# A change to a kernel

A Trainium2 kernel in raw Bass. Each change is traced through the code before it is run; then its result is given, and at the end why.

## The inputs

The reference program's inputs, by name, type and shape:

~~~text
L0_attn_x: float32 [2, 1024, 128]
L0_attn_wq: float32 [16, 64, 128]
L0_attn_wk: float32 [16, 64, 128]
L0_attn_wv: float32 [16, 64, 128]
L0_attn_wo: float32 [128, 1024]
L0_ffn_Wqkv: float32 [6, 128, 3072]
L0_ffn_q_scale: float32 [6, 64]
L0_ffn_k_scale: float32 [6, 64]
L0_ffn_Wo: float32 [6, 1024, 128]
L0_ffn_ln_g: float32 [6, 128]
L0_ffn_ln_b: float32 [6, 128]
L0_ffn_W1: float32 [6, 128, 682]
L0_ffn_b1: float32 [6, 682]
L0_ffn_W2: float32 [6, 341, 128]
L0_ffn_b2: float32 [6, 128]
L1_attn_norm_w: float32 [128]
L1_attn_Wq: float32 [128, 1024]
L1_attn_Wkv: float32 [128, 2048]
L1_attn_Wo: float32 [1024, 128]
L1_attn_q_gamma: float32 [16, 64]
L1_attn_k_gamma: float32 [16, 64]
L1_ffn_router_w: float32 [16, 128]
L1_ffn_bias: float32 [16]
L1_ffn_gate_w: float32 [16, 128, 128]
L1_ffn_up_w: float32 [16, 128, 128]
L1_ffn_down_w: float32 [16, 128, 128]
L1_ffn_sh_gate_w: float32 [128, 256]
L1_ffn_sh_up_w: float32 [128, 256]
L1_ffn_sh_down_w: float32 [256, 128]
~~~

## The kernel

This version passes the check below. Parts that the changes do not touch are left out, as marked.

~~~python
from contextlib import ExitStack
import numpy as np
import concourse.bass as bass
from concourse import mybir
from concourse.alu_op_type import AluOpType as ALU
F32 = mybir.dt.float32
BF16 = mybir.dt.bfloat16
ACT = mybir.ActivationFunctionType
AX = mybir.AxisListType
P = 128
B, S, D = 2, 1024, 128
N = B * S
NT = N // P
H, DH = 16, 64
PAIRS = H // 2
LAYERS = 6
WIN = 32
FFN_IN = int(D * 4 * 2 / 3)
FFN_PARTS = [(i * P, min(P, FFN_IN - i * P)) for i in range(-(-FFN_IN // P))]
NF = len(FFN_PARTS)
CH = 512
NCH = N // CH
E, F = 16, 128
NE = E + 2
GROUPS, TOP_GROUPS, TOP_K, ROUTE_SCALE = 4, 2, 4, 2.5
LN_EPS = 1e-5
RMS_EPS = float(np.finfo(np.float32).eps)
NEG = -1e30
# ... lines 29 to 35 stand in the diff
    shape[axis] = n
    return a.broadcast_to(shape)
class Chain:
    def __init__(self, engine, sem, start=0):
        self.engine, self.sem, self.start, self.count = engine, sem, start, 0
    def link(self, instruction):
        instruction.then_inc(self.sem, 1)
        self.count += 1
        self.engine.wait_ge(self.sem, self.start + self.count)
def start_semaphores(nc, m, sems):
    with nc.Block() as block:
        @block.gpsimd
        def _(pool):
            for i, sem in enumerate(sems):
                nc.gpsimd.memset(m.scratch[:, i:i + 1], 0.0).then_inc(sem, START)
class Memory:
    pass
def tensors(ctx, nc, prefix):
    def sb(name, shape, dt=F32):
        return ctx.enter_context(nc.sbuf_tensor(prefix + name, shape, dt))
    def ps(name, shape, dt=F32):
        return ctx.enter_context(nc.psum_tensor(prefix + name, shape, dt))
    def sem(name):
        return ctx.enter_context(nc.semaphore(prefix + name))
    return sb, ps, sem
def norm_statistics(nc, dve, link, x, stats, mv, count):
    for t in range(count):
        last = nc.vector.bn_stats(stats[:, t, :], x[:, t, :])
    link(last)
    for t in range(count):
        last = nc.vector.bn_aggr(mv[:, t, :], stats[:, t, :])
    link(last)
def load_and_norm(nc, m, d):
    with ExitStack() as ctx:
        sb, ps, sem = tensors(ctx, nc, "n0_")
# ... lines 71 to 78 left out
        x_in, const_in, pow_in, ready, dchain, rstd_ready, xn_ready, xnT_ps = map(sem, (
            "x_in", "const_in", "pow_in", "ready", "dchain", "rstd_ready", "xn_ready", "xnT_ps"))
        xT_ready, zeros = sem("xT_ready"), sem("zeros")
        block = ctx.enter_context(nc.Block())
        @block.sync
        def _(sp):
            sp.dma_start(m.x[:, :, :], d["x"].rearrange("(t p) d -> p t d", p=P)).then_inc(x_in, 16)
            sp.dma_start(m.ident[:, :], d["ident"]).then_inc(const_in, 16)
# ... lines 87 to 94 left out
        def _(pool):
            nc.gpsimd.memset(m.minus_half[:, :], -0.5).then_inc(ready, 1)
# ... lines 97 to 102 left out
            for b in range(B):
                nc.gpsimd.tensor_tensor(m.rot[:, b * 8:b * 8 + 8, :, :], m.rot_base[:, :, :, :],
                                        spread(m.rot_scale[:, :, :], 1, 8), ALU.mult).then_inc(zeros, 1)
            pool.wait_ge(dchain, 3)
            pool.wait_ge(ready, 1)
            nc.gpsimd.tensor_tensor(rstd[:, :], veps[:, :], m.minus_half[:, 0:NT], ALU.pow).then_inc(rstd_ready, 1)
        @block.vector
        def _(dve):
            chain = Chain(dve, dchain)
# ... lines 112 to 115 left out
            for t in range(NT):
                nc.vector.tensor_scalar(xn[:, t, :], m.x[:, t, :], mv[:, t, 0:1], rstd[:, t:t + 1],
                                        ALU.subtract, ALU.mult).then_inc(xn_ready, 1)
        @block.tensor
        def _(pe):
            pe.wait_ge(const_in, 6 * 16)
            for t in range(NT):
                pe.wait_ge(xn_ready, t + 1)
                nc.tensor.transpose(psT[:, t // 4, (t % 4) * P:(t % 4 + 1) * P], xn[:, t, :],
                                    m.ident[:, :]).then_inc(xnT_ps, 1)
        @block.scalar
        def _(act):
            act.wait_ge(const_in, 6 * 16)
            nc.scalar.activation(m.identb[:, :], m.ident[:, :], ACT.Copy).then_inc(xT_ready, 1)
            nc.scalar.activation(m.causal[:, :], causal[:, :], ACT.Copy).then_inc(xT_ready, 1)
            nc.scalar.activation(m.band[:, :, :], band[:, :, :], ACT.Copy).then_inc(xT_ready, 1)
# ... lines 132 to 137 left out
def causal_attention(nc, m, d):
    TB = S // P
    STEPS = [(b, qi, e) for b in range(B) for qi in range(TB) for e in range(2)]
    NS = len(STEPS)
# ... lines 142 to 148 left out
    with ExitStack() as ctx:
        sb, ps, sem = tensors(ctx, nc, "a0_")
        w = sb("w", [P, 3, P])
        wo = sb("wo", [P, D])
        QT = sb("QT", [P, N])
        KT = sb("KT", [P, N])
        V = sb("V", [P, NT, P])
        prob = sb("prob", [P, 4, S])
        probT = sb("probT", [P, 2, 2, TB, CH])
        OT = sb("OT", [P, CH])
# ... lines 159 to 161 left out
        psS = ps("psS", [P, 2, S])
        psT = ps("psT", [P, 2, BANK])
        psO = ps("psO", [P, BANK])
        psW = ps("psW", [P, BANK])
        names = ("w_in wo_in proj_ps q_ready k_ready v_ready s_ps max_done exp_done dchain norm_done t_ps "
                 "ev_act ev_dve pv_ps ot_ready wo_ps acc_done").split()
        (w_in, wo_in, proj_ps, q_ready, k_ready, v_ready, s_ps, max_done, exp_done, dchain, norm_done, t_ps,
         ev_act, ev_dve, pv_ps, ot_ready, wo_ps, acc_done) = sems = [sem(name) for name in names]
        start_semaphores(nc, m, sems)
        block = ctx.enter_context(nc.Block())
        def bank(n):
            return psS[:, (n % 4) // 2, ((n % 4) % 2) * BANK:((n % 4) % 2 + 1) * BANK]
        @block.sync
        def _(sp):
            with sp.Fori(0, PAIRS) as g:
                sp.wait_ge(proj_ps, START + g * 12)
                sp.dma_start(w[:, :, :], d["a_wqkv"][bass.ds(g, 1)].rearrange("g d x f -> (g d) x f")).then_inc(w_in, 16)
                sp.wait_ge(wo_ps, START + g * CHUNKS)
                sp.dma_start(wo[:, :], d["a_wo"][bass.ds(g, 1)].rearrange("g f d -> (g f) d")).then_inc(wo_in, 16)
        @block.tensor
        def _(pe):
            def scores(g, s):
                b, qi, e = STEPS[s]
                if s >= 2:
                    pe.wait_ge(exp_done, START + g * NS + s - 1)
                keys = (qi + 1) * P
                h = slice(64 * e, 64 * e + 64)
                for k in range(0, keys, BANK):
                    n = min(BANK, keys - k)
                    diagonal = k + n == keys
                    last = nc.tensor.matmul(psS[:, e, k:k + n], QT[h, b * S + qi * P:b * S + (qi + 1) * P],
                                            KT[h, b * S + k:b * S + k + n], start=True, stop=not diagonal)
                    if diagonal:
                        last = nc.tensor.matmul(psS[:, e, keys - P:keys], m.identb[:, :], m.causal[:, :],
                                                start=False, stop=True)
                last.then_inc(s_ps, 1)
            def transposes(g, s):
                pe.wait_ge(norm_done, START + g * NS + s + 1)
                for r in range(first_group[s], first_group[s + 1]):
                    _, k0, n = groups[r]
                    pe.wait_ge(ev_act if r % 2 == 0 else ev_dve, START + g * (NG // 2) + r // 2)
                    for j in range(n):
                        last = nc.tensor.transpose(psT[:, r % 2, j * P:(j + 1) * P],
                                                   prob[:, s % 4, (k0 + j) * P:(k0 + j + 1) * P], m.ident[:, :])
                    last.then_inc(t_ps, 1)
            def values(g, c):
                b, qc = c // 2, c % 2
                done = first_group[PER_CHUNK * (c + 1)]
                pe.wait_ge(ev_act, START + g * (NG // 2) + (done + 1) // 2)
                pe.wait_ge(ev_dve, START + g * (NG // 2) + done // 2)
                pe.wait_ge(ot_ready, START + g * CHUNKS + c)
                kts = 4 * (qc + 1)
                for kt in range(kts):
                    r0 = max(0, kt - 4 * qc) * P
                    for e in range(2):
                        last = nc.tensor.matmul(psO[64 * e:64 * e + 64, r0:CH], V[:, b * TB + kt, 64 * e:64 * e + 64],
                                                probT[:, c % 2, e, kt, r0:CH], start=kt == 0, stop=kt == kts - 1)
                last.then_inc(pv_ps, 1)
            def project(g, c):
                pe.wait_ge(ot_ready, START + g * CHUNKS + c + 1)
                pe.wait_ge(acc_done, START + g * CHUNKS + c)
                if c == 0:
                    pe.wait_ge(wo_in, START + (g + 1) * 16)
                nc.tensor.matmul(psW[:, :], wo[:, :], OT[:, :], start=True, stop=True).then_inc(wo_ps, 1)
# ... lines 226 to 299 left out
        def _(dve):
            def add_out(g, c):
                b, qc = c // 2, c % 2
                dve.wait_ge(wo_ps, START + g * CHUNKS + c + 1)
                cols = slice(b * S + qc * CH, b * S + (qc + 1) * CH)
                nc.vector.tensor_tensor(m.branchT[:, cols], m.branchT[:, cols], psW[:, :], ALU.add)\
                    .then_inc(acc_done, 1)
# ... lines 307 to 331 left out
def windowed_layers(nc, m, d):
    with ExitStack() as ctx:
        sb, ps, sem = tensors(ctx, nc, "b_")
# ... lines 335 to 340 left out
        k.KT = sb("KT", [P, 2, PAIRS, WIN + P])
# ... lines 342 to 363 left out
class WindowAttention:
# ... lines 365 to 368 left out
    def __init__(self, ctx, nc, k):
        sb, ps, sem = tensors(ctx, nc, "ba_")
        self.sems = [sem(name) for name in self.NAMES]
# ... lines 372 to 376 left out
    def emit(self, nc, m, d, k, layer):
        with ExitStack() as ctx:
            sb, ps, _ = tensors(ctx, nc, "bt_")
            W = H * DH
            xs = sb("xs", [P, 2, P])
            sq = sb("sq", [P, 2, W])
            t1 = sb("t1", [P, 2, W])
            t2 = sb("t2", [P, 2, W])
            ss = sb("ss", [P, 2, H])
            rn = sb("rn", [P, 2, H])
            hat = sb("hat", [P, 2, 2, W])
            QT = sb("QT", [P, PAIRS, P])
            win = sb("win", [P, 2, P // WIN, PAIRS * DH])
            sc = sb("sc", [P, W])
            prob = sb("prob", [P, PAIRS, 2, 2 * WIN])
# ... lines 392 to 396 left out
            OT = sb("OT", [P, PAIRS, P])
# ... lines 398 to 406 left out
            def turn(n, u, what, last):
# ... lines 408 to 410 left out
                half = (u + i) % 2
# ... lines 412 to 438 left out
            def _(pe):
                def project(n, u, what):
                    ps_, third, done = {"v": (psA, 2, s.v_ps), "k": (psB, 1, s.k_ps), "q": (psA, 0, s.q_ps)}[what]
                    if what == "v":
                        pe.wait_ge(s.xs_ready, START + layer * (NT + 1) + n + 1)
                        pe.wait_ge(s.sq_done, START + 2 * (base + n))
                        pe.wait_ge(s.rot_done, START + 2 * (base + n))
                    if what == "q":
                        pe.wait_ge(s.v_ready, START + base + n + 1)
                    for e in range(2):
                        last = nc.tensor.matmul(ps_[:, e * BANK:(e + 1) * BANK], xs[:, u, :],
                                                k.w_qkv[:, third * W + e * BANK:third * W + (e + 1) * BANK],
                                                start=True, stop=True)
                    last.then_inc(done, 1)
                def take_turn(n, u, what, last):
                    number, half, i, order = turn(n, u, what, last)
# ... lines 455 to 467 left out
                def scores(n, u):
# ... lines 469 to 487 left out
                def values(n, u):
                    pe.wait_ge(s.win_in[u], START + (base + n - u) * 80 + 160)
                    pe.wait_ge(s.sub_done, START + base + n + 1)
                    nc.tensor.matmul(psD[:, 0:1], m.identb[:, :], m.identb[:, 0:1], start=True, stop=True)
                    for hp in range(PAIRS):
                        for e in range(2):
                            for w in range(P // WIN):
                                c = e * BANK + hp * DH
                                last = nc.tensor.matmul(
                                    psD[WIN * w:WIN * (w + 1), c:c + DH],
                                    probT[64 * e:64 * e + 64, hp, WIN * w:WIN * (w + 1)],
                                    win[64 * e:64 * e + 64, u, w, hp * DH:(hp + 1) * DH],
                                    start=True, stop=True)
                    last.then_inc(s.o_ps, 1)
# ... lines 502 to 547 left out
            def _(act):
# ... lines 549 to 566 left out
                def turn_out(n, u, what, last, dst):
                    number, half, i, order = turn(n, u, what, last)
                    copy_out(number, half, dst)
                def exponential(n):
                    act.wait_ge(s.sub_done, START + base + n + 1)
                    act.wait_ge(s.sum_done, START + base + n)
                    nc.scalar.activation(prob[:, :, :, :].rearrange("p h e j -> p e h j"),
                                         sc[:, :].rearrange("p (e h j) -> p e h j", e=2, j=2 * WIN), ACT.Exp,
                                         scale=QK_SCALE)\
                        .then_inc(s.exp_done, 1)
# ... lines 577 to 609 left out
            def _(dve):
# ... lines 611 to 630 left out
                def norms(n, what, link):
                    x = {"k": 0, "q": 1}[what]
                    link(n, nc.vector.tensor_reduce(ss[:, x, :], sq[:, x, :].rearrange("p (h f) -> p h f", f=DH), AX.X, ALU.add))
                    nc.vector.tensor_scalar(ss[:, x, :], ss[:, x, :], 1e-24, None, ALU.max).then_inc(s.ss_done, 1)
# ... lines 635 to 639 left out
                def subtract_maximum(n, link):
                    dve.wait_ge(s.s_ps, START + base + n + 1)
                    scores = psD[:, :].rearrange("p (h j) -> p h j", j=2 * WIN)
# ... lines 643 to 646 left out
                def iteration(n, u, projecting, last):
                    counts = [0]
                    before = 5 + CPT * n - (2 if last else 0)
                    def link(_, ins):
                        ins.then_inc(s.dchain, 1)
                        counts[0] += 1
                        dve.wait_ge(s.dchain, START + layer * (CPT * NT) + before + counts[0])
# ... lines 654 to 673 left out
                    number, half, _, _ = turn(n, u, "w", last)
# ... lines 675 to 723 left out
class GatedFfn:
    NAMES = "xs_ready f_ps stat_done rstd_done xn_ready b_ps xnT_ready ga_ps gelu_done h_done y_ps y_done rot_done dchain".split()
    def __init__(self, ctx, nc, k):
        sb, ps, sem = tensors(ctx, nc, "bf_")
        self.sems = [sem(name) for name in self.NAMES]
        (self.xs_ready, self.f_ps, self.stat_done, self.rstd_done, self.xn_ready, self.b_ps, self.xnT_ready,
         self.ga_ps, self.gelu_done, self.h_done, self.y_ps, self.y_done, self.rot_done, self.dchain) = self.sems
    def emit(self, nc, m, d, k, layer):
        with ExitStack() as ctx:
# ... lines 733 to 816 left out
            def _(dve):
                def shift(c):
                    first = c * CH + 1
# ... lines 820 to 824 left out
                def norm(c):
                    chain = Chain(dve, s.dchain, START + layer * (2 * NCH) + 2 * c)
# ... lines 827 to 835 left out
                    nc.vector.tensor_tensor(veps[:, :], veps[:, :], mv[:, :, 1], ALU.add).then_inc(s.stat_done, 1)
# ... lines 837 to 847 left out
                for c in range(NCH):
# ... lines 849 to 852 left out
                    for i, (f0, width) in enumerate(FFN_PARTS):
                        n = c * NF + i
                        dve.wait_ge(s.gelu_done, START + g0 + n + 1)
                        nc.vector.scalar_tensor_tensor(out=h[0:width, c % 2, i, :], in0=psG[0:width, n % 2, 0, :],
                                                       scalar=k.cols[0:width, 3 + i:4 + i], in1=gel[0:width, n % 2, :],
                                                       op0=ALU.add, op1=ALU.mult).then_inc(s.h_done, 1)
                    dve.wait_ge(s.y_ps, START + c0 + c + 1)
                    cols = slice(1 + c * CH, 1 + (c + 1) * CH)
                    nc.vector.scalar_tensor_tensor(out=m.xa[:, cols], in0=psY[:, c % 2, :], scalar=b2,
                                                   in1=m.xb[:, cols], op0=ALU.add, op1=ALU.add).then_inc(s.y_done, 1)
            @block.gpsimd
            def _(pool):
                pool.wait_ge(k.ffn_in, START + (layer + 1) * 64)
                for b in range(B):
                    nc.gpsimd.tensor_tensor(m.rot[:, b * 8:b * 8 + 8, :, :], m.rot_base[:, :, :, :],
                                            spread(m.rot_scale[:, :, :], 1, 8), ALU.mult).then_inc(s.rot_done, 1)
# ... lines 869 to 872 left out
def second_norm(nc, m, d):
    with ExitStack() as ctx:
        sb, ps, sem = tensors(ctx, nc, "n1_")
# ... lines 876 to 903 left out
        psL = ps("psL", [P, NT, E])
        names = "in_ dchain x_ps x_ready stat_done pow_done xn_ready n_ps n_ready logits_ps score_done".split()
        in_, dchain, x_ps, x_ready, stat_done, pow_done, xn_ready, n_ps, n_ready, logits_ps, score_done = map(sem, names)
# ... lines 907 to 917 left out
        def _(pe):
            pe.wait_ge(dchain, 1)
            for t in range(NT):
                nc.tensor.transpose(psX[:, t // 4, (t % 4) * P:(t % 4 + 1) * P],
                                    m.branchT[:, t * P:(t + 1) * P], m.ident[:, :]).then_inc(x_ps, 1)
# ... lines 923 to 937 left out
        def _(act):
            act.wait_ge(in_, 64)
            for i in range(2 * NCH):
                act.wait_ge(n_ps, i + 1)
                cols = slice((i % NCH) * CH, (i % NCH + 1) * CH)
                if i < NCH:
                    nc.scalar.activation(m.xnT[:, cols], psN[:, i % 2, :], ACT.Copy).then_inc(n_ready, 1)
# ... lines 945 to 948 left out
            nc.scalar.activation(score[:, :, :], psL[:, :, :], ACT.Sigmoid).then_inc(score_done, 1)
        @block.gpsimd
        def _(pool):
            for i, out in enumerate((rstd, rrms)):
                pool.wait_ge(stat_done, i + 1)
                nc.gpsimd.tensor_tensor(out[:, :], eps_sum[:, :], m.minus_half[:, 0:NT], ALU.pow).then_inc(pow_done, 1)
        @block.vector
        def _(dve):
            chain = Chain(dve, dchain)
            v = nc.vector
            chain.link(v.tensor_tensor(m.branchT[:, :], m.branchT[:, :], m.xa[:, 1:1 + N], ALU.add))
            for c in range(NCH):
                dve.wait_ge(x_ps, T4 * (c + 1))
                tiles = slice(T4 * c, T4 * (c + 1))
# ... lines 963 to 966 left out
            v.tensor_scalar(eps_sum[:, :], mv[:, :, 1], LN_EPS, None, ALU.add).then_inc(stat_done, 1)
# ... lines 968 to 975 left out
            v.tensor_scalar(eps_sum[:, :], ms[:, :], 1.0 / D, RMS_EPS, ALU.mult, ALU.add).then_inc(stat_done, 1)
            dve.wait_ge(pow_done, 2)
            v.tensor_tensor(xr[:, :, :], xn[:, :, :], spread(rrms[:, :], 2, D), ALU.mult).then_inc(xn_ready, 1)
# ... lines 979 to 1004 left out
            flat = gsel[:, :, :].rearrange("p t g -> p (t g)"), gout[:, :, :].rearrange("p t g -> p (t g)")
            chain.link(v.tensor_tensor(by_group, s[:, :, :].rearrange("p t (g c) -> p (t g) c", g=GROUPS),
                                       spread(flat[0], 2, E // GROUPS), ALU.mult))
            chain.link(v.tensor_tensor(by_group, by_group, spread(flat[1], 2, E // GROUPS), ALU.add))
            ranks(masked[:, :, :], E)
            chain.link(v.tensor_scalar(masked[:, :, :], rank[:, :].rearrange("p (t i) -> p t i", i=E), float(TOP_K),
                                       None, ALU.is_lt))
            chain.link(v.tensor_tensor(masked[:, :, :], masked[:, :, :], score[:, :, :], ALU.mult))
            chain.link(v.tensor_reduce(wsum[:, :], masked[:, :, :], AX.X, ALU.add))
            chain.link(v.tensor_scalar(wsum[:, :], wsum[:, :], 1e-20, None, ALU.add))
            chain.link(v.reciprocal(wsum[:, :], wsum[:, :]))
            chain.link(v.tensor_scalar(wsum[:, :], wsum[:, :], ROUTE_SCALE, None, ALU.mult))
            v.tensor_tensor(m.combine[:, 0:E, :].rearrange("p e t -> p t e"), masked[:, :, :],
                            spread(wsum[:, :], 2, E), ALU.mult)
            v.memset(m.combine[:, E:NE, :], 1.0)
def capped_attention(nc, m, d):
    TB = S // P
    NS = B * TB * 2
# ... lines 1023 to 1030 stand in the diff
        raw = sb("raw", [P, NT, 3 * P])
        sq = sb("sq", [P, 4, 2 * P])
        ss = sb("ss", [P, NT, 4])
# ... lines 1034 to 1040 stand in the diff
        OT = sb("OT", [P, S])
        psS = ps("psS", [P, 2, S])
        psO = ps("psO", [P, S])
        psL = ps("psL", [P, BANK])
        psW = ps("psW", [P, BANK])
# ... lines 1046 to 1073 stand in the diff
                                            KT[h, b * S + kt * P:b * S + (kt + 1) * P],
                                            QT[h, b * S + c * BANK:b * S + (c + 1) * BANK], start=True, stop=True)
                last.then_inc(st_ps, 1)
            def values(g, j):
                b, kt = j // TB, j % TB
                pe.wait_ge(exp_done, START + g * NS + 2 * j + 2)
                if kt == 0:
                    pe.wait_ge(ot_ready, START + g * 2 * B + 2 * b)
                for c in range(2):
                    for e in range(2):
                        last = nc.tensor.matmul(psO[64 * e:64 * e + 64, c * BANK:(c + 1) * BANK],
                                                raw[:, b * TB + kt, 2 * P + 64 * e:2 * P + 64 * e + 64],
                                                prob[:, (2 * j + e) % 4, c * BANK:(c + 1) * BANK],
# ... lines 1087 to 1247 stand in the diff
        w_gu = sb("w_gu", [D, 2, 2, F])
        w_down = sb("w_down", [F, 2, D])
        weight = sb("weight", [P, 2, NT])
        sg = sb("sg", [F, 2, CH])
        hT = sb("hT", [F, 2, CH])
        psG = ps("psG", [P, 2, BANK])
        psU = ps("psU", [P, 2, BANK])
        psY = ps("psY", [P, 2, BANK])
        names = "w_in_even w_in_odd gu_ps silu_done h_done y_ps y_done weight_done out_done".split()
        w_in_even, w_in_odd, gu_ps, silu_done, h_done, y_ps, y_done, weight_done, out_done = sems = [sem(name) for name in names]
        start_semaphores(nc, m, sems)
        w_in = (w_in_even, w_in_odd)
        block = ctx.enter_context(nc.Block())
        PER = 2 * NCH
        @block.sync
        def _(sp):
            def load(i, u):
                e = 2 * i + u
                sp.dma_start(w_gu[:, u, :, :], d["e_gate_up"][bass.ds(e, 1)].rearrange("e d x f -> (e d) x f"))\
                    .then_inc(w_in[u], 16)
                sp.dma_start(w_down[:, u, :], d["e_down"][bass.ds(e, 1)].rearrange("e f d -> (e f) d"))\
                    .then_inc(w_in[u], 16)
# ... lines 1270 to 1281 left out
        def _(pe):
            def gate_up(i, c):
                u = c // NCH
                if c % NCH == 0:
                    pe.wait_ge(w_in[u], START + (i + 1) * 32)
# ... lines 1287 to 1312 left out
        def _(dve):
            v = nc.vector
            def add(i, c):
# ... lines 1316 to 1322 left out
            with dve.Fori(0, NE // 2) as i:
# ... lines 1324 to 1328 left out
                for c in range(PER):
# ... lines 1330 to 1332 left out
                    v.tensor_tensor(hT[:, c % 2, :], psU[:, c % 2, :], sg[:, c % 2, :], ALU.mult).then_inc(h_done, 1)
# ... lines 1334 to 1337 left out
    sb, _, _ = tensors(ctx, nc, "")
# ... lines 1339 to 1344 left out
    m.ident = sb("ident", [P, P])
# ... lines 1346 to 1349 left out
    m.ones = sb("ones", [P, P])
    m.minus_half = sb("minus_half", [P, 4 * NT])
# ... lines 1352 to 1354 left out
    m.xrT = m.xb[:, 1:]
# ... lines 1356 to 1358 left out
def shape_constants():
# ... lines 1360 to 1371 left out
    half = np.arange(0, DH, 2, dtype=np.float32)
# ... lines 1373 to 1377 left out
    scale = base[None, :].astype(np.float64) ** power[:, None]
# ... lines 1379 to 1387 left out
def laid_out(i):
    f = {k: np.asarray(v) for k, v in i.items()}
    def pairs(w):
        return w.reshape(D, PAIRS, P).transpose(1, 0, 2)
    a = {"x": f["L0_attn_x"].reshape(N, D)}
    qkv = [f[f"L0_attn_w{n}"].reshape(PAIRS, P, D).transpose(0, 2, 1) for n in "qkv"]
    a["a_wqkv"] = np.stack(qkv, axis=2)
    a["a_wo"] = f["L0_attn_wo"].reshape(D, PAIRS, P).transpose(1, 2, 0)
    def again(w):
        return np.concatenate([w, w[:1]])
    def swapped(s):
        return np.concatenate([s[:, DH // 2:], s[:, :DH // 2]], axis=1)
    qs, ks = f["L0_ffn_q_scale"], f["L0_ffn_k_scale"]
    a["rot_scale"] = again(np.stack([qs, swapped(qs), ks, swapped(ks)], axis=1))
    w = f["L0_ffn_Wqkv"].reshape(LAYERS, D, 3, PAIRS, 2, DH).transpose(0, 1, 2, 4, 3, 5)
    a["b_wqkv"] = again(w.reshape(LAYERS, D, 3 * H * DH))
    a["b_wo"] = again(f["L0_ffn_Wo"].reshape(LAYERS, PAIRS, P, D).transpose(0, 2, 1, 3))
    a["b_w1"] = f["L0_ffn_W1"]
    pad = NF * P - FFN_IN
    a["b_w2"] = np.pad(f["L0_ffn_W2"], ((0, 0), (0, pad), (0, 0))).reshape(LAYERS, NF, P, D).transpose(0, 2, 1, 3)
    b1 = np.pad(f["L0_ffn_b1"].reshape(LAYERS, 2, FFN_IN), ((0, 0), (0, 0), (0, pad))).reshape(LAYERS, 2 * NF, P)
# ... lines 1409 to 1418 stand in the diff
        return w.reshape(D, 2, F).transpose(1, 0, 2)
    a["e_gate_up"] = np.stack([np.concatenate([f["L1_ffn_gate_w"], halves(f["L1_ffn_sh_gate_w"])]),
                               np.concatenate([f["L1_ffn_up_w"], halves(f["L1_ffn_sh_up_w"])])], axis=2)
    a["e_down"] = np.concatenate([f["L1_ffn_down_w"], f["L1_ffn_sh_down_w"].reshape(2, F, D)])
    a.update(shape_constants())
    return {k: np.ascontiguousarray(v) for k, v in a.items()}
def build(nc, d, out):
    with ExitStack() as ctx:
        m = persistent(ctx, nc)
        load_and_norm(nc, m, d)
        causal_attention(nc, m, d)
        windowed_layers(nc, m, d)
        second_norm(nc, m, d)
        capped_attention(nc, m, d)
        experts(nc, m, d, out)
def kernel(**inputs):
    import concourse.bacc as bacc
    from concourse.bass_utils import run_bass_kernel_spmd
# ... lines 1437 to 1444 left out
~~~

## The check

Each version is built for the chip and then run in the instruction-level simulator with its race detector on. The run must end, and the outputs must be finite and agree with the reference within bounds. A version can fail by a data race, a semaphore race, a deadlock, NaN or inf, wrong values, a read of memory that it has not written, or a refusal by the build. The simulator fills memory that was never written with NaN and refuses most reads of bytes that still belong to an earlier tile.

## Change 1, to the kernel above

~~~diff
--- before.py
+++ after.py
@@ -29,7 +29,7 @@
 QK_SCALE = 8.0
 SOFTCLAMP = 50.0
 BANK = 512
-START = 1
+START = 4
 def spread(ap, axis, n):
     a = ap.unsqueeze(axis)
     shape = list(a.shape)
@@ -1023,8 +1023,8 @@
     NJ = NS // 2
     with ExitStack() as ctx:
         sb, ps, sem = tensors(ctx, nc, "c_")
-        gamma = sb("gamma", [P, PAIRS, 2])
-        factor = sb("factor", [P, PAIRS, 2])
+        gamma = sb("gamma", [P, PAIRS + 1, 2])
+        factor = sb("factor", [P, PAIRS + 1, 2])
         fac = sb("fac", [P, 2])
         w = sb("w", [P, 3 * P])
         wo = sb("wo", [P, D])
@@ -1034,7 +1034,7 @@
         rn = sb("rn", [P, NT, 4])
         QT = sb("QT", [P, N])
         KT = sb("KT", [P, N])
-        th = sb("th", [P, 3, S])
+        th = sb("th", [P, 4, S])
         prob = sb("prob", [P, 4, S])
         acc = sb("acc", [P, 2, S])
         rec = sb("rec", [P, 2, BANK])
@@ -1046,28 +1046,36 @@
         names = ("g_in w_in wo_in proj_ps raw_ready ss_done rn_done hat_done h_ps q_ready k_ready st_ps tanh_done "
                  "exp_done acc_done pv_ps sum_ps rec_done ot_ready wo_ps add_done dchain factor_done").split()
         (g_in, w_in, wo_in, proj_ps, raw_ready, ss_done, rn_done, hat_done, h_ps, q_ready, k_ready, st_ps, tanh_done,
-         exp_done, acc_done, pv_ps, sum_ps, rec_done, ot_ready, wo_ps, add_done, dchain, factor_done) = sems = [sem(name) for name in names]
+         exp_done, acc_done, pv_ps, sum_ps, rec_done, ot_ready, wo_ps, add_done, dchain, factor_done) = sems = \
+            [sem(name) for name in names]
         start_semaphores(nc, m, sems)
         block = ctx.enter_context(nc.Block())
-        def bank(n):
-            return psS[:, n // 2, (n % 2) * BANK:(n % 2 + 1) * BANK]
+        def prepared(g, b):
+            return 2 * g + 1 + b, (1 - b) * TB
+        EARLY = {2: [0], 3: [3], 4: [6]}
+        LATE = {2: [1, 2], 3: [4, 5], 4: [7]}
         @block.sync
         def _(sp):
             sp.dma_start(gamma[:, :, :], d["c_gamma"].rearrange("a p x -> p a x")).then_inc(g_in, 16)
+            sp.dma_start(w[:, :], d["c_wqkv"][0].rearrange("d x f -> d (x f)")).then_inc(w_in, 16)
             with sp.Fori(0, PAIRS) as g:
-                sp.wait_ge(proj_ps, START + g * NT)
-                sp.dma_start(w[:, :], d["c_wqkv"][bass.ds(g, 1)].rearrange("g d x f -> (g d) (x f)")).then_inc(w_in, 16)
                 sp.wait_ge(wo_ps, START + g * 2 * B)
                 sp.dma_start(wo[:, :], d["c_wo"][bass.ds(g, 1)].rearrange("g f d -> (g f) d")).then_inc(wo_in, 16)
+                sp.wait_ge(proj_ps, START + (g + 1) * NT)
+                sp.dma_start(w[:, :], d["c_wqkv"][bass.ds(g + 1, 1)].rearrange("g d x f -> (g d) (x f)"))\
+                    .then_inc(w_in, 16)
             sp.wait_ge(g_in, START + 16)
-            sp.wait_ge(w_in, START + PAIRS * 16)
+            sp.wait_ge(w_in, START + (PAIRS + 1) * 16)
             sp.wait_ge(wo_in, START + PAIRS * 16)
         @block.tensor
         def _(pe):
             def scores(g, s):
-                b, kt, e = s // (2 * TB), s // 2 % TB, s % 2
-                if s >= 2:
-                    pe.wait_ge(tanh_done, START + g * NS + s - 1)
+                b, kt, e = s % NS // (2 * TB), s // 2 % TB, s % 2
+                if s % (2 * TB) == 0:
+                    half = 2 * g + s // (2 * TB)
+                    pe.wait_ge(q_ready, START + 2 * half + 2)
+                    pe.wait_ge(k_ready, START + 2 * half + 1)
+                pe.wait_ge(tanh_done, START + g * NS + s - 1)
                 h = slice(64 * e, 64 * e + 64)
                 for c in range(2):
                     last = nc.tensor.matmul(psS[:, e, c * BANK:(c + 1) * BANK],
@@ -1087,161 +1095,221 @@
                                                 start=kt == 0, stop=kt == TB - 1)
                 last.then_inc(pv_ps, 1)
             def sums(g, b):
+                half, _ = prepared(g, b)
+                pe.wait_ge(k_ready, START + 2 * half + 2)
                 pe.wait_ge(acc_done, START + g * NS + (b + 1) * 2 * TB)
-                for c in range(2):
-                    pe.wait_ge(rec_done, START + g * 2 * B + 2 * b + c)
-                    if c == 0:
-                        pe.wait_ge(add_done, START + g * 2 * B + 2 * b)
+                for c, out in enumerate((psL, psW)):
                     for e in range(2):
-                        last = nc.tensor.matmul(psL[64 * e:64 * e + 64, :], m.ones[:, 0:64],
+                        last = nc.tensor.matmul(out[64 * e:64 * e + 64, :], m.ones[:, 0:64],
                                                 acc[:, e, c * BANK:(c + 1) * BANK], start=True, stop=True)
                     last.then_inc(sum_ps, 1)
-            def project(g, b):
-                pe.wait_ge(ot_ready, START + g * 2 * B + 2 * b + 2)
-                pe.wait_ge(add_done, START + g * 2 * B + 2 * b)
+            def project_out(g, b):
                 if b == 0:
                     pe.wait_ge(wo_in, START + (g + 1) * 16)
-                for c, out in enumerate((psW, psL)):
+                for c, out in enumerate((psL, psW)):
+                    pe.wait_ge(ot_ready, START + g * 2 * B + 2 * b + c + 1)
                     for t in range(4):
                         last = nc.tensor.matmul(out[:, t * P:(t + 1) * P], OT[:, (4 * c + t) * P:(4 * c + t + 1) * P],
                                                 wo[:, :], start=True, stop=True)
                     last.then_inc(wo_ps, 1)
-            def transposes(g, i):
-                pe.wait_ge(hat_done, START + g * NCH + i + 1)
-                if i >= 1:
-                    pe.wait_ge(q_ready, START + g * NCH + i)
-                    pe.wait_ge(k_ready, START + g * NCH + i)
+            def project_in(g, b, t):
+                half, first = prepared(g, b)
+                if t == 0:
+                    pe.wait_ge(add_done, START + 2 * (half - 1))
+                    if b == 1:
+                        pe.wait_ge(w_in, START + (g + 2) * 16)
+                if t >= 2:
+                    pe.wait_ge(raw_ready, START + TB * half + t - 1)
+                nc.tensor.matmul((psW, psL)[t % 2][:, 0:3 * P], m.xrT[:, (first + t) * P:(first + t + 1) * P], w[:, :],
+                                 start=True, stop=True).then_inc(proj_ps, 1)
+            def transposes(g, b, i, x):
+                half, first = prepared(g, b)
+                pe.wait_ge(hat_done, START + 2 * half + i + 1)
+                if i == 1:
+                    pe.wait_ge((q_ready, k_ready)[x], START + 2 * half + 1)
+                for t in range(4):
+                    last = nc.tensor.transpose((psW, psL)[x][:, t * P:(t + 1) * P],
+                                               raw[:, first + 4 * i + t, x * P:(x + 1) * P], m.ident[:, :])
+                last.then_inc(h_ps, 1)
+            for t in range(TB):
+                project_in(-1, 1, t)
+            for i in range(2):
                 for x in range(2):
-                    for t in range(4):
-                        last = nc.tensor.transpose(bank(2 + x)[:, t * P:(t + 1) * P],
-                                                   raw[:, 4 * i + t, x * P:(x + 1) * P], m.ident[:, :])
-                    last.then_inc(h_ps, 1)
+                    transposes(-1, 1, i, x)
+            scores(0, 0)
+            scores(0, 1)
             with pe.Fori(0, PAIRS) as g:
-                pe.wait_ge(w_in, START + (g + 1) * 16)
-                pe.wait_ge(tanh_done, START + g * NS)
-                for t in range(NT):
-                    if t >= 2:
-                        pe.wait_ge(raw_ready, START + g * NT + t - 1)
-                    nc.tensor.matmul(bank(t % 2)[:, 0:3 * P], m.xrT[:, t * P:(t + 1) * P], w[:, :],
-                                     start=True, stop=True).then_inc(proj_ps, 1)
-                    if t >= 7 and t % 4 == 3:
-                        transposes(g, t // 4 - 1)
-                transposes(g, NCH - 1)
-                pe.wait_ge(q_ready, START + (g + 1) * NCH)
-                pe.wait_ge(k_ready, START + (g + 1) * NCH)
-                scores(g, 0)
-                scores(g, 1)
                 for j in range(NJ):
-                    if j + 1 < NJ:
-                        scores(g, 2 * j + 2)
-                        scores(g, 2 * j + 3)
-                    values(g, j)
-                    if j % TB == TB - 1:
-                        sums(g, j // TB)
-                    if j % TB == 0 and j > 0:
-                        project(g, j // TB - 1)
-                project(g, B - 1)
+                    b, kt = j // TB, j % TB
+                    scores(g, 2 * j + 2)
+                    for t in EARLY.get(kt, []):
+                        project_in(g, b, t)
+                    if kt == TB - 2:
+                        transposes(g, b, 1, 0)
+                    if kt >= 1:
+                        values(g, j - 1)
+                    scores(g, 2 * j + 3)
+                    for t in LATE.get(kt, []):
+                        project_in(g, b, t)
+                    if kt == TB - 3:
+                        transposes(g, b, 0, 0)
+                        transposes(g, b, 0, 1)
+                    if kt == TB - 2:
+                        transposes(g, b, 1, 1)
+                    if kt == TB - 1:
+                        sums(g, b)
+                        values(g, j)
+                        project_out(g, b)
         @block.scalar
         def _(act):
-            act.wait_ge(factor_done, START + 1)
+            def tanh(g, s):
+                act.wait_ge(st_ps, START + g * NS + s + 1)
+                act.wait_ge(exp_done, START + g * NS + s - 3)
+                nc.scalar.activation(th[:, s % 4, :], psS[:, s % 2, :], ACT.Tanh, scale=1.0 / SOFTCLAMP)\
+                    .then_inc(tanh_done, 1)
+            def exponential(g, s):
+                act.wait_ge(tanh_done, START + g * NS + s + 1)
+                act.wait_ge(pv_ps, START + g * NJ + (s - 4) // 2 + 1)
+                act.wait_ge(acc_done, START + g * NS + s - 3)
+                nc.scalar.activation(prob[:, s % 4, :], th[:, s % 4, :], ACT.Exp,
+                                     scale=SOFTCLAMP * DH ** -0.5).then_inc(exp_done, 1)
+            def raw_out(g, b, t):
+                half, first = prepared(g, b)
+                act.wait_ge(proj_ps, START + TB * half + t + 1)
+                nc.scalar.activation(raw[:, first + t, :], (psW, psL)[t % 2][:, 0:3 * P], ACT.Copy)\
+                    .then_inc(raw_ready, 1)
+            def q_out(g, b, i):
+                half, first = prepared(g, b)
+                if i == 0 and b == 1:
+                    act.wait_ge(factor_done, START + g + 3)
+                act.wait_ge(h_ps, START + 4 * half + (1, 3)[i])
+                nc.scalar.activation(QT[:, (first + 4 * i) * P:(first + 4 * i + 4) * P], psW[:, :], ACT.Copy,
+                                     scale=fac[:, 0:1]).then_inc(q_ready, 1)
+            for t in range(TB):
+                raw_out(-1, 1, t)
+            q_out(-1, 1, 0)
+            q_out(-1, 1, 1)
+            tanh(0, 0)
+            tanh(0, 1)
+            exponential(0, 0)
             with act.Fori(0, PAIRS) as g:
-                def q_out(i):
-                    act.wait_ge(h_ps, START + g * 2 * NCH + 2 * i + 1)
-                    if i == 0:
-                        act.wait_ge(factor_done, START + g + 2)
-                    nc.scalar.activation(QT[:, i * CH:(i + 1) * CH], bank(2), ACT.Copy, scale=fac[:, 0:1])\
-                        .then_inc(q_ready, 1)
-                for t in range(NT):
-                    act.wait_ge(proj_ps, START + g * NT + t + 1)
-                    nc.scalar.activation(raw[:, t, :], bank(t % 2)[:, 0:3 * P], ACT.Copy).then_inc(raw_ready, 1)
-                    if t >= 9 and t % 4 == 1:
-                        q_out(t // 4 - 2)
-                q_out(NCH - 2)
-                q_out(NCH - 1)
-                for s in range(NS + 1):
-                    if s < NS:
-                        act.wait_ge(st_ps, START + g * NS + s + 1)
-                        if s >= 3:
-                            act.wait_ge(exp_done, START + g * NS + s - 2)
-                        else:
-                            act.wait_ge(exp_done, START + g * NS)
-                        nc.scalar.activation(th[:, s % 3, :], psS[:, s % 2, :], ACT.Tanh, scale=1.0 / SOFTCLAMP)\
-                            .then_inc(tanh_done, 1)
-                    if s >= 1:
-                        act.wait_ge(tanh_done, START + g * NS + s)
-                        if s >= 5:
-                            act.wait_ge(pv_ps, START + g * NJ + (s - 5) // 2 + 1)
-                            act.wait_ge(acc_done, START + g * NS + s - 4)
-                        nc.scalar.activation(prob[:, (s - 1) % 4, :], th[:, (s - 1) % 3, :], ACT.Exp,
-                                             scale=SOFTCLAMP * DH ** -0.5).then_inc(exp_done, 1)
+                for j in range(NJ):
+                    b, kt = j // TB, j % TB
+                    if kt == TB - 2:
+                        q_out(g, b, 0)
+                    tanh(g, 2 * j + 2)
+                    exponential(g, 2 * j + 1)
+                    for t in EARLY.get(kt, []):
+                        raw_out(g, b, t)
+                    if kt == TB - 2:
+                        q_out(g, b, 1)
+                    tanh(g, 2 * j + 3)
+                    exponential(g, 2 * j + 2)
+                    for t in LATE.get(kt, []):
+                        raw_out(g, b, t)
         @block.gpsimd
         def _(pool):
+            def norms(g, b, i):
+                half, first = prepared(g, b)
+                pool.wait_ge(ss_done, START + 2 * half + i + 1)
+                tiles = slice(first + 4 * i, first + 4 * i + 4)
+                nc.gpsimd.tensor_tensor(rn[:, tiles, :], ss[:, tiles, :],
+                                        m.minus_half[:, 0:16].rearrange("p (t h) -> p t h", h=4), ALU.pow)\
+                    .then_inc(rn_done, 1)
+            for i in range(2):
+                norms(-1, 1, i)
             with pool.Fori(0, PAIRS) as g:
-                for i in range(NCH):
-                    pool.wait_ge(ss_done, START + g * NCH + i + 1)
-                    tiles = slice(4 * i, 4 * i + 4)
-                    nc.gpsimd.tensor_tensor(rn[:, tiles, :], ss[:, tiles, :],
-                                            m.minus_half[:, 0:16].rearrange("p (t h) -> p t h", h=4), ALU.pow)\
-                        .then_inc(rn_done, 1)
+                for b in range(B):
+                    for i in range(2):
+                        norms(g, b, i)
         @block.vector
         def _(dve):
             v = nc.vector
+            def squares(g, b, i):
+                half, first = prepared(g, b)
+                chain = Chain(dve, dchain, START + 4 * half + 2 * i)
+                tiles = slice(first + 4 * i, first + 4 * i + 4)
+                dve.wait_ge(raw_ready, START + TB * half + 4 * i + 4)
+                qk = raw[:, tiles, 0:2 * P]
+                chain.link(v.tensor_tensor(sq[:, :, :], qk, qk, ALU.mult))
+                chain.link(v.tensor_reduce(ss[:, tiles, :], sq[:, :, :].rearrange("p t (h f) -> p t h f", f=DH),
+                                           AX.X, ALU.add))
+                v.tensor_scalar(ss[:, tiles, :], ss[:, tiles, :], 1e-24, None, ALU.max).then_inc(ss_done, 1)
+            def normed(g, b, i):
+                half, first = prepared(g, b)
+                tiles = slice(first + 4 * i, first + 4 * i + 4)
+                dve.wait_ge(rn_done, START + 2 * half + i + 1)
+                heads = raw[:, tiles, 0:2 * P].rearrange("p t (h f) -> p t h f", f=DH)
+                v.tensor_tensor(heads, heads, spread(rn[:, tiles, :], 3, DH), ALU.mult).then_inc(hat_done, 1)
+            def factors(g):
+                dve.wait_ge(q_ready, START + 4 * (g + 1))
+                v.tensor_copy(fac[:, :], factor[:, bass.ds(g + 1, 1), :].rearrange("p g x -> p (g x)"))\
+                    .then_inc(factor_done, 1)
+            def k_out(g, b, i):
+                half, first = prepared(g, b)
+                if i == 0 and b == 1:
+                    dve.wait_ge(factor_done, START + g + 3)
+                dve.wait_ge(h_ps, START + 4 * half + (2, 4)[i])
+                v.tensor_scalar(KT[:, (first + 4 * i) * P:(first + 4 * i + 4) * P], psL[:, :], fac[:, 1:2], None,
+                                ALU.mult).then_inc(k_ready, 1)
+            def accumulate(g, s):
+                kt, e = s // 2 % TB, s % 2
+                dve.wait_ge(exp_done, START + g * NS + s + 1)
+                if kt == 0:
+                    dve.wait_ge(sum_ps, START + g * 2 * B + s // (2 * TB) * 2)
+                    v.tensor_copy(acc[:, e, :], prob[:, s % 4, :]).then_inc(acc_done, 1)
+                else:
+                    dve.wait_ge(acc_done, START + g * NS + s - 1)
+                    v.tensor_tensor(acc[:, e, :], acc[:, e, :], prob[:, s % 4, :], ALU.add).then_inc(acc_done, 1)
+            def divide(g, b):
+                first = START + g * 2 * B + 2 * b
+                for c, sums in enumerate((psL, psW)):
+                    dve.wait_ge(sum_ps, first + c + 1)
+                    v.reciprocal(rec[:, c, :], sums[:, :]).then_inc(rec_done, 1)
+                dve.wait_ge(wo_ps, first)
+                dve.wait_ge(pv_ps, START + g * NJ + (b + 1) * TB)
+                for c in range(2):
+                    dve.wait_ge(rec_done, first + c + 1)
+                    v.tensor_tensor(OT[:, c * BANK:(c + 1) * BANK], psO[:, c * BANK:(c + 1) * BANK],
+                                    rec[:, c, :], ALU.mult).then_inc(ot_ready, 1)
+            def add_out(g, b):
+                for c, out in enumerate((psL, psW)):
+                    dve.wait_ge(wo_ps, START + g * 2 * B + 2 * b + c + 1)
+                    tiles = slice(b * TB + 4 * c, b * TB + 4 * c + 4)
+                    v.tensor_tensor(m.x[:, tiles, :], m.x[:, tiles, :],
+                                    out[:, :].rearrange("p (t f) -> p t f", f=D), ALU.add).then_inc(add_done, 1)
             dve.wait_ge(g_in, START + 16)
             v.tensor_scalar(factor[:, :, :], gamma[:, :, :], 1.0, DH ** 0.5, ALU.add, ALU.mult).then_inc(factor_done, 1)
             dve.wait_ge(factor_done, START + 1)
+            v.tensor_copy(fac[:, :], factor[:, 0, :]).then_inc(factor_done, 1)
+            for i in range(2):
+                squares(-1, 1, i)
+            for i in range(2):
+                normed(-1, 1, i)
+            for i in range(2):
+                k_out(-1, 1, i)
+            accumulate(0, 0)
             with dve.Fori(0, PAIRS) as g:
-                chain = Chain(dve, dchain, START + g * (2 * NCH))
-                def k_out(i):
-                    dve.wait_ge(h_ps, START + g * 2 * NCH + 2 * i + 2)
-                    if i == 0:
-                        dve.wait_ge(factor_done, START + g + 2)
-                    v.tensor_scalar(KT[:, i * CH:(i + 1) * CH], bank(3), fac[:, 1:2], None, ALU.mult)\
-                        .then_inc(k_ready, 1)
-                v.tensor_copy(fac[:, :], factor[:, bass.ds(g, 1), :].rearrange("p g x -> p (g x)"))\
-                    .then_inc(factor_done, 1)
-                for i in range(NCH):
-                    tiles = slice(4 * i, 4 * i + 4)
-                    dve.wait_ge(raw_ready, START + g * NT + 4 * i + 4)
-                    qk = raw[:, tiles, 0:2 * P]
-                    chain.link(v.tensor_tensor(sq[:, :, :], qk, qk, ALU.mult))
-                    chain.link(v.tensor_reduce(ss[:, tiles, :], sq[:, :, :].rearrange("p t (h f) -> p t h f", f=DH),
-                                               AX.X, ALU.add))
-                    v.tensor_scalar(ss[:, tiles, :], ss[:, tiles, :], 1e-24, None, ALU.max).then_inc(ss_done, 1)
-                    if i >= 2:
-                        k_out(i - 2)
-                    dve.wait_ge(rn_done, START + g * NCH + i + 1)
-                    heads = qk.rearrange("p t (h f) -> p t h f", f=DH)
-                    v.tensor_tensor(heads, heads, spread(rn[:, tiles, :], 3, DH), ALU.mult).then_inc(hat_done, 1)
-                k_out(NCH - 2)
-                k_out(NCH - 1)
-                def add_out(b):
-                    for c, out in enumerate((psW, psL)):
-                        dve.wait_ge(wo_ps, START + g * 2 * B + 2 * b + c + 1)
-                        tiles = slice(b * TB + 4 * c, b * TB + 4 * c + 4)
-                        v.tensor_tensor(m.x[:, tiles, :], m.x[:, tiles, :],
-                                        out[:, :].rearrange("p (t f) -> p t f", f=D), ALU.add).then_inc(add_done, 1)
-                for s in range(NS):
-                    b, kt, e = s // (2 * TB), s // 2 % TB, s % 2
-                    dve.wait_ge(exp_done, START + g * NS + s + 1)
-                    if kt == 0:
-                        dve.wait_ge(sum_ps, START + g * 2 * B + 2 * b)
-                        v.tensor_copy(acc[:, e, :], prob[:, s % 4, :]).then_inc(acc_done, 1)
-                    else:
-                        dve.wait_ge(acc_done, START + g * NS + s - 1)
-                        v.tensor_tensor(acc[:, e, :], acc[:, e, :], prob[:, s % 4, :], ALU.add).then_inc(acc_done, 1)
-                    if s % (2 * TB) == 2 * TB - 1:
-                        for c in range(2):
-                            dve.wait_ge(sum_ps, START + g * 2 * B + 2 * b + c + 1)
-                            v.reciprocal(rec[:, c, :], psL[:, :]).then_inc(rec_done, 1)
-                            dve.wait_ge(rec_done, START + g * 2 * B + 2 * b + c + 1)
-                            if c == 0:
-                                dve.wait_ge(wo_ps, START + g * 2 * B + 2 * b)
-                                dve.wait_ge(pv_ps, START + g * NJ + (b + 1) * TB)
-                            v.tensor_tensor(OT[:, c * BANK:(c + 1) * BANK], psO[:, c * BANK:(c + 1) * BANK],
-                                            rec[:, c, :], ALU.mult).then_inc(ot_ready, 1)
-                    if s % (2 * TB) == 1 and s > 2 * TB:
-                        add_out(b - 1)
-                add_out(B - 1)
+                for j in range(NJ):
+                    b, kt = j // TB, j % TB
+                    if kt == 4:
+                        squares(g, b, 0)
+                    if kt == 5:
+                        normed(g, b, 0)
+                        squares(g, b, 1)
+                    if kt == 6:
+                        normed(g, b, 1)
+                        k_out(g, b, 0)
+                    if kt == 7:
+                        k_out(g, b, 1)
+                    accumulate(g, 2 * j + 1)
+                    if kt == TB - 1:
+                        divide(g, b)
+                    accumulate(g, 2 * j + 2)
+                    if kt == TB - 1:
+                        add_out(g, b)
+                    if j == TB:
+                        factors(g)
 def experts(nc, m, d, out):
     with ExitStack() as ctx:
         sb, ps, sem = tensors(ctx, nc, "e_")
@@ -1409,10 +1477,11 @@
     a["b_cols"] = np.concatenate([f["L0_ffn_ln_g"][:, None], f["L0_ffn_ln_b"][:, None], f["L0_ffn_b2"][:, None], b1],
                                  axis=1).transpose(0, 2, 1)
     q, (k, v) = f["L1_attn_Wq"], np.split(f["L1_attn_Wkv"], 2, axis=1)
-    a["c_wqkv"] = np.stack([pairs(q), pairs(k), pairs(v)], axis=2)
+    a["c_wqkv"] = again(np.stack([pairs(q), pairs(k), pairs(v)], axis=2))
     a["c_wo"] = f["L1_attn_Wo"].reshape(PAIRS, P, D)
     a["c_norm_w"] = f["L1_attn_norm_w"].reshape(D, 1)
-    a["c_gamma"] = np.stack([f["L1_attn_q_gamma"].reshape(PAIRS, P), f["L1_attn_k_gamma"].reshape(PAIRS, P)], axis=2)
+    a["c_gamma"] = again(np.stack([f["L1_attn_q_gamma"].reshape(PAIRS, P), f["L1_attn_k_gamma"].reshape(PAIRS, P)],
+                                  axis=2))
     a["router_w"] = f["L1_ffn_router_w"].T
     a["router_bias"] = f["L1_ffn_bias"]
     def halves(w):
~~~

### Trace

1. The hunks, in order.
 - `START` goes from 1 to 4; every semaphore raised by `start_semaphores` begins there.
 - `gamma` and `factor` grow to 9 rows.
 - `th` goes from 3 to 4 slots (+4096 bytes).
 - Body of `capped_attention`: `prepared`, `EARLY` and `LATE` are new. SP loads `w` one pair ahead. PE, ACT, Pool and DVE prepare one batch half during the attention of the other. `psW` and `psL` now carry projections (even and odd t), transposes (q and k), sums and output projections. `psS` only carries scores.
 - `laid_out`: `c_wqkv` and `c_gamma` get a ninth row.

2. START and the low waits. The lowest new targets are `START + g * NS + s - 3` at g=0, s=0, which is 1; `acc_done` likewise 1; `pv_ps` at s=0, START+(−4)//2+1 = 3; and `add_done` in the prologue, START−2 = 2. None is negative, and each is met by the initial 4. The increment comes from `.then_inc(sem, START)` on a memset, now 4. The Trainium skill's overview says compute semaphores increment by 1; whether a builder refuses a 4 is not shown by the printed lines.

3. Rows and shapes. `again` appends `w[:1]`, so `c_wqkv` is [9, 128, 3, 128] and `bass.ds(g + 1, 1)` at g=7 reads row 8. `factor[:, bass.ds(g + 1, 1), :]` at g=7 also reads row 8. `sp.wait_ge(w_in, START + (PAIRS + 1) * 16)` counts one early load plus eight. In bounds.

4. Space. The printed buffers of this phase add up to about 97 KB with `th` at 16384 bytes; growth is small. PSUM: 4+2+1+1 banks = 8.

5. Is `w` overwritten too early? The loop load waits `proj_ps >= START + (g + 1) * NT`. At g=0: 8 prologue projections plus 8 of b=0 make 16. The b=1 half waits `w_in >= START + 32`, the second load. Closed by `pe.wait_ge(w_in, START + (g + 2) * 16)`.

6. Counts of halves. `prepared(-1,1)` gives half 0, first 0; (0,0) gives 1 and 8; (0,1) gives 2 and 0; (7,1) gives 16 and 0. `hat_done`, `q_ready` and `k_ready` get 2 per half, `h_ps` 4 and `raw_ready` 8. All targets agree. `dchain` gets 4 links per half and starts at START+4·half+2i. `factor_done` is 2 after the prologue, and `factors(0)` makes it 3, matching `START + g + 3`.

7. Scores. `scores(0,16)` is issued at j=7 and waits `q_ready >= START+4`, `k_ready >= START+3`. Are K tiles 4 to 7 ready for kt=4? `sums` waits `k_ready >= START + 2 * half + 2` before that for later halves. For half 0, `scores(0,8)` at j=3 needs tanh(6), which ACT issues after exp(4). Exp(4) waits `acc_done >= START+1`, so `accumulate(0,0)` is done, and that follows `k_out(-1,1,1)` on DVE, an in-order queue. Closed.

8. `raw` reuse. At b=1 `raw_out(0,1,0)` writes tile 0, read by values(0,0). It waits for `proj_ps` of a matmul issued at kt=2, after values(0,7). The TensorE page says matmuls complete in program order. Closed.

9. `psL` on entering the loop. `k_out(-1,1,1)` reads `psL` on DVE and raises `k_ready` to START+2. The next writer is `project_in(0,0,1)`, in `LATE[2]`. Does PE wait for that read?
 - `scores(0,0)` waits `k_ready >= START+1` only, the first `k_out`.
 - `project_in(0,0,0)` waits `add_done >= START + 2 * (half - 1)` = START, met from the beginning. `t >= 2` excludes a `raw_ready` wait for t=1.
 - At j=2 PE also waits in `scores(0,6)` for tanh count 5, in `values(0,1)` for exp count 4, and in `scores(0,7)` for tanh count 6, that is tanh(0) to tanh(5).
 - ACT order at j=1 is tanh(4), exp(3), tanh(5), exp(4). Exp(3) waits `acc_done >= START+0`, already met. Exp(4), the first to wait for DVE's accumulate(0), comes after tanh(5).
 So no chain of waits leads from the second `k_out` to the matmul that overwrites `psL`. This is an unordered read and write of one bank. `psW` at the same place is fine: `scores(0,0)` waits `q_ready >= START+2`.

10. The same bank in the steady loop, g=0, b=0 (half 1). At kt=4 ACT issues tanh(10), exp(9), raw_out(6), tanh(11), exp(10), raw_out(7); the last reads `psL`. PE at kt=5 issues scores(12), values(4), scores(13), then `transposes(0,0,0,0)` into `psW` and `transposes(0,0,0,1)` into `psL`.
 - scores(13) waits for 12 tanhs, up to tanh(11). That covers raw_out(6) and `psW`, but raw_out(7) comes later in ACT's queue.
 - values(4) waits for exp(9).
 - `hat_done >= START + 2 * half + 1` is raised by `normed(g,b,0)`, which DVE issues at kt=5 before `squares(g, b, 1)`, the only waiter on all 8 `raw_ready` counts. Before it DVE waited for exp(10), again ahead of raw_out(7).
 - For i=0 `transposes` has no `k_ready` wait.
 The read by raw_out(7) is unordered with the transpose's write, on every half prepared in the loop. In the prologue both `squares` calls precede `normed`, so that half is covered.

11. Correction on strength: by ordinary durations both reads probably finish first, since `normed` and an accumulate lie between exp(10) and the transpose. Values would then come out right, but nothing orders the accesses, and the PSUM page asks for semaphore guarding by bank × quadrant.

12. Remaining bank handovers. `sums` writes `psW` after q_out(1): acc count 16 implies exp(15), issued after q_out(1) at j=6. `project_out` into `psL` waits `ot_ready`, which follows both reciprocals on DVE. `project_in` of the next half waits `add_done`. `psO` at kt=0 is held by `ot_ready`. These close.

13. `th` and `prob`. tanh(s) waits for exp(s−4) and uses slot s%4. Exp(s) waits for accumulate(s−4) and the pv of its pair. At the end of g=7, exp(7,32) waits for pv count START+127 and acc count START+253, both reached. No cycle appears: PE at j=7 needs acc 16, which needs exp(15), which needs tanh(15), all from earlier scores.

14. Weighing. Arithmetic, shapes and progress hold, and the unseen treatment of an increment of 4 is a minor doubt. Two `psL` handovers have no ordering on any schedule: first `k_out(-1,1,1)` against `project_in(0,0,1)`, then raw_out(7) against `transposes(g,b,0,1)`. The race detector is expected to report a data race on `psL`.

Verdict before the run: it fails with a data race (chance of passing: 17 in 100).

### Result

The version failed with a data race.

~~~text
PsumBankConflict: PSUM bank conflict (core 0): PE WRITE(c_psL) and the earlier DVE READ(c_psL) both use PSUM bank 6, partitions 0-31, and nothing orders them: the earlier instruction is DVE instruction #3413 and engine PE is only synchronized with DVE instructions through #3412.
Prior Instruction I-5603 : DVE TensorScalarPtr wait:S[c_h_ps]>=8 out=[dt.float32@c_KT_set+512:[[2048, 128], [1, 512]]] in=[dt.float32@c_psL_set:[[512, 128], [1, 512]], dt.float32@c_fac_set+1:[[2, 128], [1, 1]]] op0=AluOpType.mult reverse0=False op1=AluOpType.bypass reverse1=False apply_transpose=False is_tensor_scalar_addr=False is_scalar_tensor_tensor=False is_tensor_tensor_scan=False negate_second_output=False  update:S[c_k_ready]++1
Current Instruction I-4686 :  PE Matmult out=[dt.float32@c_psL_set:[[512, 128], [1, 384]]] in=[dt.float32@c_w_set:[[384, 128], [1, 384]], dt.float32@xbT_set+1153:[[2049, 128], [1, 128]]] start_tensor_calc=True stop_tensor_calc=True tile_size=(128, 128) tile_position=(0, 0)  update:S[c_proj_ps]++1
~~~

## Trying a fix

Step 9 found it: `h_ps>=8` and `c_KT_set+512` identify `k_out(-1,1,1)`, DVE #3413; `xbT_set+1153` identifies `project_in(0,0,1)`. PE needs a wait counting both previous-half `k_ready` increments. Step 10's unordered `psL` handover from `raw_out(7)` needs all eight `raw_ready` counts.

~~~diff
--- before.py
+++ after.py
@@ -1117,4 +1117,5 @@
                 if t == 0:
                     pe.wait_ge(add_done, START + 2 * (half - 1))
+                    pe.wait_ge(k_ready, START + 2 * half)
                     if b == 1:
                         pe.wait_ge(w_in, START + (g + 2) * 16)
@@ -1126,4 +1127,5 @@
                 half, first = prepared(g, b)
                 pe.wait_ge(hat_done, START + 2 * half + i + 1)
+                pe.wait_ge(raw_ready, START + TB * (half + 1))
                 if i == 1:
                     pe.wait_ge((q_ready, k_ready)[x], START + 2 * half + 1)
~~~

For half 1 the first wait requires `START + 2`, so both prologue `k_out` reads precede the projection. The second requires all eight raw copies before either transpose bank is overwritten. Neither should deadlock: the prologue reads need no loop projection, and `raw_out(7)` needs only work PE issued by kt=4. No space changes. A further hidden bank or semaphore conflict is the main remaining risk; the other printed handovers recount correctly. Chance of passing: 88 in 100.

The patched version passed the check.

The pass confirms that the two waits together remove the reported conflict and leave progress and values intact; the patched version was not run on a chip. The `k_ready` wait cures the fault. The `raw_ready` wait orders the second handover, but no run tested it alone. The waits order slightly more than the two `psL` handovers need: the t=0 projection and the first q transposes write `psW` yet now wait too. The `k_ready` wait at t=1 and the `raw_ready` wait at i=0, x=1 would suffice.

## Why change 1 failed

The deciding rule is that two engines may not use one bank × quadrant without an order between them. It comes from the message and agrees with the Trainium skill's PSUM page. By that page an overlap would raise a collision error and can corrupt data; whether these accesses overlap in time on a chip was not run.

Before the change, projections used `bank(t % 2)` and K transposes `bank(3)`, and `k_ready >= START + (g + 1) * NCH` stood before `scores(g, 0)`.

The trace in hindsight. Step 9 decided it: it names the reported pair, and its counts of START+1 against START+2 hold. Step 10's second handover also recounts. The detector stopped before that pair, so it was never reported; the patched version orders it.

The result settles step 2's doubt: the build accepted an increment of 4. Step 11's durations, "both reads probably finish first", are a guess that no run shows. The patched version's pass agrees with steps 12 and 13 on the remaining handovers and on progress.

To carry over. When a change makes several uses share a PSUM bank, check that each new access is ordered, directly or through a chain of waits and queue order, after the last accesses that other engines made to the same bank and quadrant in the previous use, in the prologue as well as in the loop. A wait for the first of two reads does not cover the second.
